# A change to a kernel

A Trainium2 kernel in raw Bass. Each change is traced through the code before it is run; then its result is given, and at the end why.

## The inputs

From the reference program:

~~~python
kernel_name = 'mk_adj_ffn_d4_adj_r2_d029d0'
~~~

The reference program's inputs, by name, type and shape:

~~~text
x: float32 [32, 256, 128]
adj: float32 [256, 256]
L0_gnn_W1: float32 [128, 128]
L0_gnn_b1: float32 [128]
L0_gnn_W2: float32 [128, 128]
L0_gnn_b2: float32 [128]
L0_ffn_gate_w: float32 [128, 8]
L0_ffn_gate_b: float32 [8]
L0_ffn_W1: float32 [8, 128, 256]
L0_ffn_b1: float32 [8, 256]
L0_ffn_W2: float32 [8, 256, 128]
L0_ffn_b2: float32 [8, 128]
L1_gnn_W1: float32 [256, 128]
L1_gnn_b1: float32 [256]
L1_gnn_g1: float32 [256]
L1_gnn_be1: float32 [256]
L1_gnn_W2: float32 [128, 256]
L1_gnn_b2: float32 [128]
L1_gnn_g2: float32 [128]
L1_gnn_be2: float32 [128]
L1_ffn_W_gat: float32 [128, 16]
L1_ffn_att_src: float32 [4, 4]
L1_ffn_att_dst: float32 [4, 4]
L1_ffn_b_gat: float32 [16]
L1_ffn_ln_gamma: float32 [16]
L1_ffn_ln_beta: float32 [16]
L1_ffn_W1: float32 [4, 128, 256]
L1_ffn_b1: float32 [4, 256]
L1_ffn_W2: float32 [4, 256, 128]
L1_ffn_b2: float32 [4, 128]
L1_ffn_edge_index: int32 [2, 524288]
L2_gnn_Wg0: float32 [128, 128]
L2_gnn_bg0: float32 [128]
L2_gnn_Wg1: float32 [128, 128]
L2_gnn_bg1: float32 [128]
L2_gnn_Wih: float32 [4, 512, 128]
L2_gnn_Whh: float32 [4, 512, 128]
L2_gnn_bih: float32 [4, 512]
L2_gnn_bhh: float32 [4, 512]
L2_ffn_router_w1: float32 [128, 64]
L2_ffn_router_b1: float32 [64]
L2_ffn_router_w2: float32 [64, 6]
L2_ffn_router_b2: float32 [6]
L2_ffn_expert_w1: float32 [6, 128, 128]
L2_ffn_expert_b1: float32 [6, 128]
L2_ffn_expert_w2: float32 [6, 128, 128]
L2_ffn_expert_b2: float32 [6, 128]
L2_ffn_expert_w3: float32 [6, 128, 128]
L2_ffn_expert_b3: float32 [6, 128]
L3_gnn_W_lin: float32 [128, 128]
L3_gnn_W_val: float32 [128, 128]
L3_gnn_a: float32 [4, 32]
L3_gnn_W_out: float32 [128, 128]
L3_gnn_src: int32 [256]
L3_gnn_dst: int32 [256]
L3_ffn_Wg: float32 [128, 8]
L3_ffn_bg: float32 [8]
L3_ffn_bias: float32 [8]
L3_ffn_W1: float32 [8, 128, 256]
L3_ffn_b1: float32 [8, 256]
L3_ffn_W2: float32 [8, 256, 128]
L3_ffn_b2: float32 [8, 128]
~~~

## The kernel

This version passes the check below. Parts that the changes do not touch are left out, as marked.

~~~python
from contextlib import ExitStack
import numpy as np
import concourse.bass as bass
from concourse import mybir
P = 128
B, N, D = 32, 256, 128
HALF = N // P
TOK = B * N
T = TOK // P
GRP = 4
NG = T // GRP
COLS = GRP * P
# ... lines 13 to 23 left out
    def __call__(self, ins, lag=0):
        self.free(ins)
        self.eng.wait_ge(self.sem, self.start + self.n - lag)
    def free(self, ins):
        self.n += 1
        ins.then_inc(self.sem, 1)
# ... lines 30 to 36 left out
    def sb(self, name, shape, dt=F32):
        return self.ctx.enter_context(self.nc.sbuf_tensor(f"{self.tag}_{name}", shape, dt))
    def ps(self, name, shape, dt=F32):
        return self.ctx.enter_context(self.nc.psum_tensor(f"{self.tag}_{name}", shape, dt))
    def sem(self, name):
        return self.nc.alloc_semaphore(name=f"{self.tag}_{name}")
    def sems(self, *names):
        return [self.sem(n) for n in names]
# ... lines 45 to 48 left out
def setup_constants(nc, g, s, adj):
    g.ident = s.sb("ident", [P, P])
    g.ones = s.sb("ones", [P, P])
# ... lines 52 to 59 left out
    with Scope(nc, "const") as c:
        (zeroed, made, loaded) = c.sems("zeroed", "made", "loaded")
        with nc.Block() as block:
# ... lines 63 to 67 left out
            def _(pool):
# ... lines 69 to 75 left out
                nc.gpsimd.affine_select(out=g.tile_lanes[:, :], in_=g.tile_lanes[:, :], compare_op=ALU.is_ge, fill=0.0,
                                        base=0, pattern=[[-8, BLOCK]], channel_multiplier=1).then_inc(zeroed, 1)
                nc.gpsimd.affine_select(out=g.expert_lanes[:, :, :], in_=g.expert_lanes[:, :, :], compare_op=ALU.not_equal, fill=1.0,
                                        base=0, pattern=[[0, BLOCK], [-1, 8]], channel_multiplier=1).then_inc(made, 1)
                nc.gpsimd.affine_select(out=g.ident[:, :], in_=g.ident[:, :], compare_op=ALU.not_equal, fill=1.0,
                                        base=0, pattern=[[-1, P]], channel_multiplier=1).then_inc(made, 1)
# ... lines 82 to 90 left out
                nc.gpsimd.affine_select(out=g.tile_lanes[:, :], in_=g.tile_lanes[:, :], compare_op=ALU.is_ge, fill=0.0,
                                        base=7, pattern=[[8, BLOCK]], channel_multiplier=-1).then_inc(made, 1)
# ... lines 93 to 102 left out
BLOCK = 16
# ... lines 104 to 126 left out
def layer_norm(nc, g, tag, xn, xnT, loads=(), rows=None, route=None, known=False):
# ... lines 128 to 131 left out
    with Scope(nc, tag) as s:
# ... lines 133 to 147 left out
        stats_done, aggr_done, std_done, dve_step, norm_ready, dve_xn, act_xn, transposed, copied, loaded = s.sems(
            "stats_done", "aggr_done", "std_done", "dve_step", "norm_ready", "dve_xn", "act_xn", "transposed", "copied", "loaded")
# ... lines 150 to 155 left out
        with nc.Block() as block:
# ... lines 157 to 166 left out
            if route is not None:
                @block.gpsimd
                def _(pool):
# ... lines 170 to 172 left out
                    for t in range(route.block):
                        at = t * (P + route.width)
# ... lines 175 to 198 left out
            def _(act):
# ... lines 200 to 203 left out
                for i in range(NG + behind + 3):
                    if i < NG:
                        if xn is None and i >= 2:
                            act.wait_ge(transposed, i - 1)
                        for k in on_act:
                            t = i * GRP + k
                            nc.scalar.activation(target(t), g.x[:, t, :], ACT.Identity, bias=nmr[:, t:t + 1],
                                                 scale=rstd[:, t:t + 1]).then_inc(act_xn, 1)
# ... lines 212 to 296 left out
def gates(nc, g, tag, E, kind, b2, logits=None, score_bias=None, scores=None, choice=None):
    with Scope(nc, tag) as s:
# ... lines 299 to 312 left out
        (dve_step, exp_in, exp_out, gate_ready, spread_mm, spread_done, gt_mm, gt_copied, bias_mm, bias_added) = s.sems(
            "dve_step", "exp_in", "exp_out", "gate_ready", "spread_mm", "spread_done", "gt_mm", "gt_copied", "bias_mm", "bias_added")
        with nc.Block() as block:
# ... lines 316 to 333 left out
            def _(act):
                act.wait_ge(spread_mm, 1)
                for t in range(BLOCK):
                    nc.scalar.activation(biases[:, t, :], pw[:, 0:D], ACT.Identity, bias=g.zero1[:, :],
                                         scale=g.tile_lanes[:, t:t + 1]).then_inc(spread_done, 1)
# ... lines 339 to 349 left out
            def _(dve):
# ... lines 351 to 370 left out
                else:
                    nc.vector.tensor_tensor(e2[:, :], m2[:, :], m1[:, :], ALU.subtract).then_inc(exp_in, 1)
# ... lines 373 to 388 left out
        py = s.ps("py", [P, 2, GRP, P])
# ... lines 390 to 450 left out
FIRST = 4
ROUND = 8388608.0
def slotted_experts(nc, g, tag, xnT, rows, choice, E, W1, b1, W2, CH, func, columns=(), last_layer=False, counted=None):
    sel1, sel2, w1, w2 = choice
    DENSE = T - SPARSE
    GROUPS = DENSE // GRP
# ... lines 457 to 462 left out
    with Scope(nc, tag) as s:
# ... lines 464 to 466 left out
        hs = s.sb("hs", [P, 4, CH, P])
# ... lines 468 to 472 left out
        both = s.sb("both", [P, E, SPARSE])
# ... lines 474 to 478 left out
        base = s.sb("base", [P, E])
# ... lines 480 to 487 left out
        py = s.ps("py", [P, 2, GRP, P])
# ... lines 489 to 503 left out
        with nc.Block() as block:
# ... lines 505 to 654 left out
            def _(dve):
# ... lines 656 to 764 left out
                turns, late = (GROUPS - FIRST) * E, 3
# ... lines 766 to 797 left out
def load_experts(nc, g, s, tag, W1, b1, W2, b2):
    E, _, H = W1.shape
    CH = H // P
# ... lines 801 to 825 left out
        py = s.ps("py", [P, 2, GRP, P])
# ... lines 827 to 894 left out
def transpose_blocks(nc, g, tag, jobs):
    with Scope(nc, tag) as s:
        tp = s.ps("tp", [P, 2, COLS])
        turned, copied = s.sems("turned", "copied")
        with nc.Block() as block:
# ... lines 900 to 907 left out
            def _(act):
                for n, (dst, src) in enumerate(jobs):
                    act.wait_ge(turned, n + 1)
                    q, p = dst.shape
                    nc.scalar.activation(dst, tp[0:q, n % 2, 0:p], ACT.Copy).then_inc(copied, 1)
# ... lines 913 to 953 left out
def linear_T(nc, g, tag, ins, W, outs, func, bias, stats=None):
    K, M = len(ins), len(outs)
# ... lines 956 to 990 left out
def to_tokens(nc, g, tag, inT, W, bias, dst, add=False, x_back=None):
# ... lines 992 to 1024 left out
def aggregate_into_x(nc, g, tag, src, M):
    with Scope(nc, tag) as s:
        acc = s.ps("acc", [P, 2, HALF, GRP, P])
        srcv = src[:, :, :].rearrange("p (b h) d -> p b h d", h=HALF)
        xv = g.x[:, :, :].rearrange("p (b h) d -> p b h d", h=HALF)
# ... lines 1030 to 1057 left out
def batch_norm(nc, g, tag, chunks, gamma, beta, func, stats, W=None, outs=None, bias=None, out_stats=None):
    M = len(chunks)
    with Scope(nc, tag) as s:
# ... lines 1061 to 1065 left out
        aggr_done, std_done, dve_step, affine_ready, applied, done, moved, counted = s.sems(
            "aggr_done", "std_done", "dve_step", "affine_ready", "applied", "done", "moved", "counted")
        with nc.Block() as block:
            @block.vector
            def _(dve):
# ... lines 1071 to 1077 left out
                nc.vector.tensor_tensor(sh[:, :], beta, sh[:, :], ALU.subtract).then_inc(affine_ready, 1)
# ... lines 1079 to 1094 left out
            def _(act):
# ... lines 1096 to 1098 left out
                for i in range(NG):
                    for m in range(M):
                        y = chunks[m][:, bass.ts(i, COLS)]
                        nc.scalar.activation(y, y, func, bias=sh[:, m:m + 1], scale=sc[:, m:m + 1]).then_inc(applied, 1)
# ... lines 1103 to 1126 left out
def normal_adjacency(nc, g, tag, AhT):
    with Scope(nc, tag) as s:
# ... lines 1129 to 1134 left out
        dve_step, deg_done, root_done, diag_done, row_done = s.sems("dve_step", "deg_done", "root_done", "diag_done", "row_done")
        with nc.Block() as block:
            @block.vector
            def _(dve):
# ... lines 1139 to 1147 left out
                dve.wait_ge(root_done, 1)
# ... lines 1149 to 1157 left out
            def _(act):
                act.wait_ge(deg_done, 1)
                nc.scalar.activation(dinv[:, :], dinv[:, :], ACT.Sqrt).then_inc(root_done, 1)
# ... lines 1161 to 1177 left out
        gates_mm, gates_act, cell_done, tanh_done, state_done, dve_step, xs_done = s.sems(
            "gates_mm", "gates_act", "cell_done", "tanh_done", "state_done", "dve_step", "xs_done")
# ... lines 1180 to 1309 left out
HEADS, EXP = 4, 4
HE = HEADS * EXP
ROWS = HE + HEADS
SUB = 8
SHIFT_ROOM = 70.0
def leaky(nc, link, out, z, slope=0.2):
# ... lines 1316 to 1355 left out
def collect_tops(nc, dve, link, out, src, chunks, each, us):
    at = [0] * chunks
    width = src.shape[1] // chunks
    for r in range(each // 8):
        got = []
        for c in range(chunks):
            if r > 0:
                dve.wait_ge(link.sem, at[c])
# ... lines 1364 to 1383 left out
class EdgeLists:
# ... lines 1385 to 1405 left out
        self.base = k.sb("base", [P, L2])
# ... lines 1407 to 1412 left out
        self.link = None
# ... lines 1414 to 1453 left out
        self.link = Chain(dve, self.step)
# ... lines 1455 to 1467 left out
    def program(self, dve):
        nc, g, t, link, step = self.nc, self.g, self.t, self.link, self.step
        tt, ts, stt = nc.vector.tensor_tensor, nc.vector.tensor_scalar, nc.vector.scalar_tensor_tensor
        C, L1, L2, R = t.C, t.L1, t.L2, t.R
        LAST = TOK - 1
# ... lines 1473 to 1575 left out
    ts = nc.vector.tensor_scalar
# ... lines 1577 to 1590 left out
def gat_scores(nc, g, tag, ph, att_src, att_dst, b_gat, ln_g, ln_b, scores, lstm):
    LAST = TOK - 1
# ... lines 1593 to 1598 left out
    with Scope(nc, tag) as s:
# ... lines 1600 to 1616 left out
        with Scope(nc, tag + "n") as n:
# ... lines 1618 to 1623 left out
            prod = n.sb("prod", [P, T, HEADS, EXP])
            nothing = n.sb("nothing", [P, ROWS])
# ... lines 1626 to 1703 left out
        with Scope(nc, tag + "r") as k:
# ... lines 1705 to 1715 left out
            prod = k.sb("prod", [P, 2, ROWS, T])
# ... lines 1717 to 1849 left out
        with Scope(nc, tag + "s") as k:
            PER = 24
# ... lines 1852 to 1873 left out
            (dve_step, ident_done, hot16_set, hot_set, turned_done, hotT_set, aims_done, z_set, w_set, msg_set, acc_done) = k.sems(
# ... lines 1875 to 1881 left out
            with nc.Block() as block:
# ... lines 1883 to 1895 left out
                def _(dve):
# ... lines 1897 to 1926 left out
                    for t in range(T):
# ... lines 1928 to 1931 left out
                        if t >= 2:
                            dve.wait_ge(w_set, t - 1)
# ... lines 1934 to 1936 left out
                        tt(z[:, b, :, :], z[:, b, :, :], aimed[:, b, :, HEADS:], ALU.subtract).then_inc(z_set, 1)
# ... lines 1938 to 1940 left out
                        dve.wait_ge(w_set, t + 1)
# ... lines 1942 to 1953 left out
                def _(act):
                    def turn(t):
                        b = t % 2
                        act.wait_ge(turned_done, t + 1)
                        if t >= 2:
                            act.wait_ge(aims_done, t - 1)
                        nc.scalar.activation(hotT[:, b, :, :].rearrange("p c e -> p (c e)"), turned[b][:, 0:DEEP * P],
                                             ACT.Copy).then_inc(hotT_set, 1)
                    def narrow(t):
                        b = t % 2
                        act.wait_ge(hot_set, t + 1)
                        if t >= 2:
                            act.wait_ge(turned_done, t - 1)
                        nc.scalar.activation(hot16[:, b, :, :], hot[:, t % HB, :, :], ACT.Copy).then_inc(hot16_set, 1)
# ... lines 1968 to 1972 left out
                    for t in range(T):
# ... lines 1974 to 1977 left out
                        nc.scalar.activation(msg[:, t % 2, :, HE:], z[:, t % 2, :, :], ACT.Exp).then_inc(w_set, 1)
# ... lines 1979 to 1983 left out
                def _(pe):
                    def turn(t):
# ... lines 1986 to 1991 left out
                        last.then_inc(turned_done, 1)
# ... lines 1993 to 2011 left out
                    for t in range(T):
# ... lines 2013 to 2020 left out
                        at = (t % PER) * ROWS
# ... lines 2022 to 2027 left out
        with Scope(nc, tag + "f") as f:
            num = f.sb("num", [P, T, HEADS, EXP])
            den = f.sb("den", [P, T, HEADS])
# ... lines 2031 to 2036 left out
            with nc.Block() as block:
# ... lines 2038 to 2048 left out
                def _(act):
                    for n, (dst, src) in enumerate(lstm.turns):
                        act.wait_ge(turned, n + 1)
                        nc.scalar.activation(dst, tp[:, n % 2, 0:P], ACT.Copy).then_inc(copied, 1)
                    act.wait_ge(root_in, 1)
                    nc.scalar.activation(v[:, :], v[:, :], ACT.Sqrt, bias=g.eps5[:, :], scale=1.0 / HE).then_inc(root_out, 1)
# ... lines 2055 to 2091 left out
def edge_attention(nc, g, tag, W_lin, W_val, a, W_out, src, dst):
# ... lines 2093 to 2095 left out
    with Scope(nc, tag) as s:
# ... lines 2097 to 2105 left out
        both = s.sb("both", [P, HALF, E])
# ... lines 2107 to 2110 left out
        with Scope(nc, tag + "i") as k:
# ... lines 2112 to 2120 left out
            loaded, zeroed, dve_step, hot_done, gathered, log_in, log_out, amat_loaded, place_done, sorted_done = k.sems(
                "loaded", "zeroed", "dve_step", "hot_done", "gathered", "log_in", "log_out", "amat_loaded", "place_done", "sorted_done")
            with nc.Block() as block:
                @block.sync
                def _(sp):
# ... lines 2126 to 2130 left out
                    sp.wait_ge(zeroed, 1)
# ... lines 2132 to 2135 left out
                def _(dve):
                    link = Chain(dve, dve_step)
                    nc.vector.memset(amat[:, :], 0.0).then_inc(zeroed, 1)
# ... lines 2139 to 2203 left out
        with Scope(nc, tag + "m") as k:
# ... lines 2205 to 2211 left out
            ps = k.ps("ps", [P, B, EC, HEADS])
# ... lines 2213 to 2215 left out
            (dve_step, leaky_done, dots_done, sc_done, turned, exp_in, exp_out, ex_turned, ex_copied, sum_done,
             loop_step) = k.sems("dve_step", "leaky_done", "dots_done", "sc_done", "turned", "exp_in", "exp_out",
                                 "ex_turned", "ex_copied", "sum_done", "loop_step")
            with nc.Block() as block:
                @block.vector
                def _(dve):
# ... lines 2222 to 2225 left out
                    dve.wait_ge(dots_done, 1)
# ... lines 2227 to 2232 left out
                    link(nc.vector.tensor_scalar(sT[:, :], pt[:, :], low[:, :], None, ALU.subtract))
# ... lines 2234 to 2237 left out
                    link(nc.vector.tensor_tensor(ex[:, :], sT[:, :], mx[:, :], ALU.subtract))
# ... lines 2239 to 2254 left out
                def _(pe):
# ... lines 2256 to 2259 left out
                    last.then_inc(dots_done, 1)
# ... lines 2261 to 2274 left out
        aggregate_T(nc, g, tag + "a2", vals, hot_e[:, 0, :, :], zT, ACT.Copy)
        to_tokens(nc, g, tag + "t1", zT, WT[:, 2, :], None, g.x, add=True)
LEVELS = 5
# ... lines 2278 to 2281 left out
def laplacian(nc, g, tag, Bm):
    with Scope(nc, tag) as s:
# ... lines 2284 to 2289 left out
        dve_step, deg_done, root_done, diag_done, row_done = s.sems("dve_step", "deg_done", "root_done", "diag_done", "row_done")
        with nc.Block() as block:
            @block.vector
            def _(dve):
# ... lines 2294 to 2299 left out
                dve.wait_ge(root_done, 1)
# ... lines 2301 to 2317 left out
                for h in range(HALF):
                    d = Bm[:, h, bass.ts(h, P)]
                    link(nc.vector.tensor_tensor(d, d, g.ident[:, :], ALU.subtract))
            @block.scalar
            def _(act):
                act.wait_ge(deg_done, 1)
                nc.scalar.activation(dinv[:, :], dinv[:, :], ACT.Sqrt).then_inc(root_done, 1)
            @block.tensor
            def _(pe):
                pe.wait_ge(diag_done, HALF)
                for h in range(HALF):
                    last = nc.tensor.matmul(drow[:, bass.ts(h, P)], g.ones[:, :], tmp[:, h, 0:P], start=True, stop=True)
                last.then_inc(row_done, 1)
STEP_ROOM, STRIP_ROOM = (1.0, 1.4), 2.6
LOADING = 6
def tridiagonalise(nc, g, tag, Bm, As, VV, dL, eL, lists):
    STRIP = 32
    LAST = N - 2
    starts = list(range(0, LAST, STRIP))
    with Scope(nc, tag) as s:
        below = s.sb("below", [P, HALF, N])
        eye = s.sb("eye", [P, HALF, N])
        Z = s.sb("Z", [P, 2, HALF, 2 + 2 * STRIP])
        Zs = s.sb("Zs", [P, HALF, 2 * STRIP])
        ZT = s.sb("ZT", [2 * STRIP, 2, N])
        ya = s.sb("ya", [P, HALF, N, 2])
        junk = s.sb("junk", [P, 2, HALF, 2 * STRIP])
        corr = s.sb("corr", [P, HALF])
        y = s.sb("y", [P, HALF])
# ... lines 2347 to 2352 stand in the diff
        KV = s.sb("KV", [P, N])
        KK = s.sb("KK", [P, N])
        VA = s.sb("VA", [P, N])
# ... lines 2356 to 2362 stand in the diff
        own = s.ps("own", [P, 512])
        prod = s.ps("prod", [P, 512])
        late = s.ps("late", [P, 512])
# ... lines 2366 to 2376 stand in the diff
            return i // STRIP
        with nc.Block() as block:
            @block.gpsimd
            def _(pool):
                for m in (below, eye):
                    nc.gpsimd.memset(m[:, :, :], 1.0).then_inc(zeroed, 1)
                pool.wait_ge(zeroed, 2)
                for m, op in ((below, ALU.is_gt), (eye, ALU.is_equal)):
                    nc.gpsimd.affine_select(out=m[:, :, :], in_=m[:, :, :], compare_op=op, fill=0.0, base=0,
                                            pattern=[[P, HALF], [-1, N]], channel_multiplier=1).then_inc(masks, 1)
                lists.constants(pool)
                pool.wait_ge(lists.filled, 16)
                pool.wait_ge(lists.pos_done, 1)
                for j in range(SPLIT):
                    pool.wait_ge(w_set, LAST - SPLIT + j + 1)
                    scatter_edge(nc, g, pool, j)
            @block.sync
            def _(sp):
                lists.loads(sp)
                lists.stores(sp)
                sp.wait_ge(g.x_loaded, 32)
            @block.vector
            def _(dve):
                tt, ts, stt = nc.vector.tensor_tensor, nc.vector.tensor_scalar, nc.vector.scalar_tensor_tensor
                link = Chain(dve, dve_step)
                lists.begin(dve)
                dve.wait_ge(masks, 2)
                link.free(nc.vector.memset(VV[:, :, :], 0.0))
                link.free(nc.vector.memset(ya[:, :, :, :], 0.0))
                link.free(nc.vector.memset(NB[:, :], 0.0))
                link.free(nc.vector.memset(pick[:, :, :], 0.0))
                link.free(nc.vector.tensor_copy(As[:, :, :], Bm[:, :, :]))
                link(tt(Z[:, 0, :, 0], Bm[:, :, 0], below[:, :, 0], ALU.mult))
                dve.sem_inc(x_set, 1)
                dve.sem_inc(init, 1)
                def column(h, r, b, J):
                    pairs = Z[:, b, h, 1:1 + 2 * J].rearrange("p (j t) -> p j t", t=2)
                    by_row = own[:, 1:1 + 2 * J].rearrange("p (j t) -> p j t", t=2)[:, :, ::-1]
                    return nc.vector.tensor_tensor_reduce(
                        out=junk[:, 0, h, 0:2 * J].rearrange("p (j t) -> p j t", t=2), in0=pairs, in1=by_row, scale=1.0,
                        scalar=As[:, h, r:r + 1], op0=ALU.mult, op1=ALU.add, accum_out=ya[:, h, r, 1:2])
                def keep_vectors(i, k, b):
                    n = i + 1 - k * STRIP
                    link(ts(moved[:, 0:n], ZF[:, k * STRIP:i + 1], -1.0, 1.0, ALU.mult, ALU.add))
                    for h, top in ((0, min(n, P - 1 - k * STRIP)), (1, n)):
# ... lines 2422 to 2443 stand in the diff
                            by_dot = dots[:, 1:1 + 2 * J].rearrange("p (j t) -> p j t", t=2)[:, :, ::-1]
                            link.free(nc.vector.tensor_tensor_reduce(
                                out=junk[:, 1, h, 0:2 * J].rearrange("p (j t) -> p j t", t=2), in0=pairs, in1=by_dot, scale=1.0,
# ... lines 2447 to 2453 stand in the diff
                    if J > 0:
                        for h in hs:
                            link.free(column(h, r, b, J))
                    else:
                        link.free(nc.vector.tensor_copy(ya[:, h0:, r, 1], As[:, h0:, r]))
# ... lines 2459 to 2517 stand in the diff
                        if k > 0:
                            dve.wait_ge(turned_done, k)
                        link(nc.vector.tensor_copy(Zs[:, nh[0]:, :].rearrange("p h (j t) -> p h j t", t=2),
                                                   Z[:, b, nh[0]:, 1:1 + 2 * STRIP].rearrange("p h (j t) -> p h j t", t=2)[:, :, :, ::-1]))
                        dve.sem_inc(swapped, 1)
                        keep_vectors(i, k, b)
                        lists.fill(STRIP_ROOM, i)
                        dve.wait_ge(rank_done, k + 1)
                        c0 = nh[0] * P
                        for m in nh:
                            link.free(tt(As[:, m, c0:], As[:, m, c0:], rank[:, m, c0:], ALU.add))
                        dve.wait_ge(dve_step, link.n)
                        dve.sem_inc(applied, 1)
                    elif i >= LOADING:
                        lists.fill(STEP_ROOM[1 - h0], i)
                keep_vectors(LAST - 1, strip_of(LAST - 1), strip_of(LAST - 1) % 2)
                J, b = LAST % STRIP, strip_of(LAST) % 2
                dve.wait_ge(own_done, LAST + 1)
                link.free(column(1, N - 1, b, J))
                link.free(ts(NB[:, LAST:LAST + 1], own[:, 0:1], -1.0, None, ALU.mult))
                dve.wait_ge(va_kept, LAST)
                dve.wait_ge(dve_step, link.n)
                link.free(tt(pick[:, :, 1:N], ya[:, :, 1:N, 1], eye[:, :, 1:N], ALU.mult))
                link(tt(pick[:, :, 0:1], Bm[:, :, 0:1], eye[:, :, 0:1], ALU.mult))
                dve.sem_inc(picked, 1)
                span = slice(0, LAST)
                link.free(tt(KV[:, span], KV[:, span], VA[:, span], ALU.mult))
                link(tt(V1[:, span], V1[:, span], V1[:, span], ALU.mult))
                link(tt(KK[:, span], KK[:, span], V1[:, span], ALU.mult))
                link(tt(KV[:, span], KV[:, span], KK[:, span], ALU.add))
                dve.wait_ge(diag_done, 1)
                link.free(nc.vector.tensor_copy(dL[:, 0, :], diag_row[:, :]))
                link(ts(eL[:, 0, :], NB[:, :], -1.0, None, ALU.mult))
                link(stt(dL[:, 0, 1:N - 1], KV[:, span], 2.0, dL[:, 0, 1:N - 1], ALU.mult, ALU.add))
                lists.drain(LAST)
            @block.tensor
            def _(pe):
                pe.wait_ge(init, 1)
                for i in range(LAST):
                    b, J, hs = strip_of(i) % 2, i % STRIP, halves(i)
                    r, h1 = i + 1, (i + 1) // P
                    pe.wait_ge(x_set, i + 1)
                    if J == 0 and i > 0:
                        pe.wait_ge(applied, strip_of(i))
                    nc.tensor.matmul(prod[:, hs[0]:hs[0] + 1], As[:, hs[0], bass.ts(hs[0], P)], Z[:, b, hs[0], 0:1], start=True,
                                     stop=(hs[0] == 1))
                    pe.wait_ge(w_set, i)
                    for h in hs:
                        last = nc.tensor.matmul(dots[:, 0:1 + 2 * J], Z[:, b, h, 0:1].to_broadcast([P, P]), Z[:, b, h, 0:1 + 2 * J],
                                                start=(h == hs[0]), stop=(h == 1))
                    last.then_inc(dots_done, 1)
                    if i == lists.num_at + 1:
                        lists.lane_starts(pe)
                    last = nc.tensor.matmul(own[:, 0:1 + 2 * J], eye[:, h1, r:r + 1].to_broadcast([P, P]), Z[:, b, h1, 0:1 + 2 * J],
# ... lines 2572 to 2586 stand in the diff
                    if J == STRIP - 1 and i + 1 < LAST:
                        k = strip_of(i)
                        nh = halves(i + 1)
                        pe.wait_ge(swapped, k + 1)
                        if k > 0:
                            pe.wait_ge(turned_kept, k)
                        for h in nh:
                            nc.tensor.transpose(turned[:, 0, bass.ts(h, P)], Z[:, b, h, 1:1 + 2 * STRIP], g.ident[:, :])
                            last = nc.tensor.transpose(turned[:, 1, bass.ts(h, P)], Zs[:, h, :], g.ident[:, :])
                        last.then_inc(turned_done, 1)
                        pe.wait_ge(turned_kept, k + 1)
                        c0 = nh[0] * P
                        for m in nh:
                            last = nc.tensor.matmul(rank[:, m, c0:], ZT[:, 1, bass.ts(m, P)], ZT[:, 0, c0:], start=True, stop=True)
                        last.then_inc(rank_done, 1)
                J, b = LAST % STRIP, strip_of(LAST) % 2
                pe.wait_ge(x_set, LAST + 1)
                pe.wait_ge(w_set, LAST)
                nc.tensor.matmul(own[:, 0:1 + 2 * J], eye[:, 1, N - 1:N].to_broadcast([P, P]), Z[:, b, 1, 0:1 + 2 * J],
                                 start=True, stop=True).then_inc(own_done, 1)
                pe.wait_ge(picked, 1)
                for h in range(HALF):
                    last = nc.tensor.matmul(diag_row[:, :], g.ones[:, :], pick[:, h, :], start=(h == 0), stop=(h == 1))
                last.then_inc(diag_done, 1)
            @block.scalar
            def _(act):
                for i in range(LAST):
                    act.wait_ge(dots_done, i + 1)
                    nc.scalar.activation(w["root"], dots[:, 0:1], ACT.Sqrt).then_inc(root_done, 1)
# ... lines 2616 to 2621 stand in the diff
                    nc.scalar.activation(VA[:, i:i + 1], late[:, 1:2], ACT.Copy).then_inc(va_kept, 1)
                    J, k = i % STRIP, strip_of(i)
                    if J == STRIP - 1 and i + 1 < LAST:
                        c0 = halves(i + 1)[0] * P
                        act.wait_ge(turned_done, k + 1)
                        nc.scalar.activation(ZT[:, :, c0:], turned[:, :, c0:], ACT.Copy).then_inc(turned_kept, 1)
def apply_reflections(nc, g, tag, VV, X):
    SQUARINGS = 7
    with Scope(nc, tag) as s:
        VT = s.sb("VT", [P, HALF, N])
        L = s.sb("L", [P, HALF, P])
        LT = s.sb("LT", [P, HALF, P])
        R = s.sb("R", [P, HALF, P])
        low = s.sb("low", [P, P])
        G = s.sb("G", [P, HALF, P])
        tmp = s.sb("tmp", [P, HALF, P])
        tau = s.sb("tau", [P, HALF])
        ntau = s.sb("ntau", [P, HALF])
        W = s.sb("W", [P, N])
        pa = s.ps("pa", [P, 512])
        pb = s.ps("pb", [P, 512])
        pc = s.ps("pc", [P, 512])
        transpose_blocks(nc, g, tag + "t", [(VT[:, b, bass.ts(a, P)], VV[:, a, bass.ts(b, P)]) for a in range(HALF) for b in range(HALF)])
        mm_done, dve_step, low_done, ready = s.sems("mm_done", "dve_step", "low_done", "ready")
        with nc.Block() as block:
            @block.gpsimd
            def _(pool):
                nc.gpsimd.affine_select(out=low[:, :], in_=g.ones[:, :], compare_op=ALU.is_gt, fill=0.0, base=0,
# ... lines 2650 to 2730 left out
def tridiagonal_rows(nc, g, tag, dL, eL):
    with Scope(nc, tag) as s:
        rho = s.sb("rho", [P, N])
        (dve_step,) = s.sems("dve_step")
# ... lines 2735 to 2749 left out
def eigenvalues(nc, g, tag, dL, eL, lam):
    H = P // 2
    PER = N // H
    W = PER * POINTS
    M = N // 2
# ... lines 2755 to 2761 left out
    with Scope(nc, tag) as s:
# ... lines 2763 to 2785 left out
        ps = s.sb("ps", [P, W])
# ... lines 2787 to 2799 left out
         under_set, total_done) = s.sems("dve_step", "kk_done", "coeffs_set", "shifts_set", "scaled", "rows", "a_rows", "signed",
# ... lines 2801 to 2804 left out
        with nc.Block() as block:
# ... lines 2806 to 2817 left out
            def _(act):
# ... lines 2819 to 2823 left out
                for turn in range(PASSES):
# ... lines 2825 to 2827 left out
                    nc.scalar.activation(sg[:, 0:2, :], m[:, (turn * nruns) % 2, 1, :].unsqueeze(1).to_broadcast([P, 2, W]), ACT.Sign,
                                         scale=2.0 ** 60, bias=tiny[:, :]).then_inc(signed, 1)
                    coefficients(turn, 1, 0, RUNS[1])
                    for n, (c, a, b) in enumerate(groups):
                        act.wait_ge(rows, turn * (M - 1) + top[n] - 1)
                        nc.scalar.activation(sg[:, first[c] + a + 1:first[c] + b + 1, :],
                                             m[:, (turn * nruns + c) % 2, a + 2:b + 2, :], ACT.Sign,
                                             scale=2.0 ** 60, bias=tiny[:, :]).then_inc(signed, 1)
# ... lines 2836 to 2856 left out
            def _(dve):
# ... lines 2858 to 2889 left out
                for turn in range(PASSES):
# ... lines 2891 to 2897 left out
                    base, groups0 = turn * (M - 1), turn * (len(groups) + 1)
# ... lines 2899 to 2905 left out
                    for c, n in enumerate(RUNS):
                        buf = (turn * nruns + c) % 2
                        link.free(ts(u[:, first[c] % 2, :], m[:, buf, 0, :], nn[:, first[c]:first[c] + 1], None, ALU.mult))
                        for i in range(n):
                            k = first[c] + i
                            dve.wait_ge(a_rows, base + k)
                            if i > 0:
                                dve.wait_ge(rows, base + k - 1)
# ... lines 2914 to 2926 left out
                        dve.wait_ge(rows, base + first[c] + n - 1)
# ... lines 2928 to 2972 left out
def eigenvectors(nc, g, tag, dL, eL, lam, V, W1, loads):
# ... lines 2974 to 2978 left out
    with Scope(nc, tag) as s:
# ... lines 2980 to 3013 left out
        summed, centred, squared, std_set, rstd_set, xn_set, x_turned, xT_set, xw_done, x_set, loaded = s.sems(
            "summed", "centred", "squared", "std_set", "rstd_set", "xn_set", "x_turned", "xT_set", "xw_done", "x_set", "loaded")
        FROM = 10
        PER = T // 4
# ... lines 3018 to 3021 left out
        last = s.sb("last", [P, PAIRS])
# ... lines 3023 to 3034 left out
         norm_out) = s.sems("dve_step", "pivot_step", "squares", "ne2_set", "nl_set", "filled", "top_in", "top_out", "rte_in",
                            "rte_out", "root_in", "root_out", "norm_in", "norm_out")
        with nc.Block() as block:
# ... lines 3038 to 3053 left out
            def _(pe):
                pe.wait_ge(top_in, 1)
                nc.tensor.matmul(psum_top[:, :], g.ones[:, :], top[:, :], start=True, stop=True).then_inc(top_out, 1)
                pe.wait_ge(loaded, 16 * len(loads))
                for i in range(NG):
# ... lines 3059 to 3065 left out
                    if i >= 2:
                        pe.wait_ge(x_set, i - 1)
# ... lines 3068 to 3076 left out
            def _(act):
                def roots(k):
# ... lines 3079 to 3081 left out
                    nc.scalar.activation(v["root"], v["sq0"], ACT.Sqrt, bias=g.ones[:, 0:1]).then_inc(root_out, 1)
                act.wait_ge(nl_set, 1)
                for L in range(L5):
                    for c in range(HALF):
                        for a, d in enumerate((dL[:, L, :], dL[:, L, ::-1])):
                            nc.scalar.activation(q[:, :, a, L, c], d, ACT.Identity, scale=LARGE, bias=nl[:, c:c + 1]).then_inc(filled, 1)
                def normal_rows(i):
                    for t in range(i * GRP, (i + 1) * GRP):
                        nc.scalar.activation(g.x[:, t, :], g.x[:, t, :], ACT.Identity, bias=nmr[:, t:t + 1],
                                             scale=rstd[:, t:t + 1]).then_inc(xn_set, 1)
                def keep_turned(i):
# ... lines 3093 to 3095 left out
                    nc.scalar.activation(xT[:, i % 2, :], tp[:, i % 2, :], ACT.Copy).then_inc(xT_set, 1)
                def keep_product(i):
                    act.wait_ge(xw_done, i + 1)
                    nc.scalar.activation(g.x[:, bass.ts(i, GRP), :], xw[:, i % 2, :, :], ACT.Copy).then_inc(x_set, 1)
                for k in range(SWEEPS):
# ... lines 3101 to 3107 left out
                    if k == 5:
                        act.wait_ge(summed, T)
                        nc.scalar.activation(nmean[:, :], total[:, :], ACT.Copy, scale=-1.0 / D).then_inc(centred, 1)
# ... lines 3111 to 3117 left out
                    if k == 9:
                        act.wait_ge(squared, T)
                        nc.scalar.activation(std[:, :], spread2[:, :], ACT.Sqrt, bias=g.eps5[:, :], scale=1.0 / D).then_inc(std_set, 1)
# ... lines 3121 to 3132 left out
                act.wait_ge(x_set, NG)
# ... lines 3134 to 3340 left out
        mm_done, copied, dve_step = s.sems("mm_done", "copied", "dve_step")
# ... lines 3342 to 3406 left out
def laplacian_vectors(nc, g, tag, U, UT, x_in, W1_in):
    with Scope(nc, tag) as s:
# ... lines 3409 to 3411 left out
        dL = s.sb("dL", [P, LEVELS, N])
        eL = s.sb("eL", [P, LEVELS, N])
        lam = s.sb("lam", [P, HALF])
        with Scope(nc, "eg") as e:
# ... lines 3416 to 3418 left out
            with Scope(nc, tag + "_t") as inner:
                As = inner.sb("As", [P, HALF, N])
# ... lines 3421 to 3605 left out
~~~

## The check

Each version is built for the chip and then run in the instruction-level simulator with its race detector on. The run must end, and the outputs must be finite and agree with the reference within bounds. A version can fail by a data race, a semaphore race, a deadlock, NaN or inf, wrong values, a read of memory that it has not written, or a refusal by the build. The simulator fills memory that was never written with NaN and refuses most reads of bytes that still belong to an earlier tile.

## Change 1, to the kernel above

~~~diff
--- before.py
+++ after.py
@@ -2347,6 +2347,10 @@
         yn = s.sb("yn", [P, HALF])
         base = s.sb("base", [P, HALF])
         still = s.sb("still", [P, HALF])
+        xb = s.sb("xb", [P, HALF])
+        xv = s.sb("xv", [P, HALF])
+        yb = s.sb("yb", [P, HALF])
+        vn = s.sb("vn", [P, HALF])
         vm = s.sb("vm", [P, HALF])
         NB = s.sb("NB", [P, N])
         V1 = s.sb("V1", [P, N])
@@ -2356,7 +2360,7 @@
         ZF = s.sb("ZF", [P, N])
         moved = s.sb("moved", [P, STRIP])
         pick = s.sb("pick", [P, HALF, N])
-        names = ["sgn", "ax", "ns", "root", "den", "nk", "nkh", "knk", "c1"]
+        names = ["sgn", "ax", "ns", "root", "den", "nk", "nkh", "vy"]
         row = s.sb("row", [P, len(names)])
         w = {n: row[:, k:k + 1] for k, n in enumerate(names)}
         dots = s.ps("dots", [P, 512])
@@ -2366,11 +2370,12 @@
         turned = s.ps("turned", [2 * STRIP, 2, N])
         rank = s.ps("rank", [P, HALF, N])
         diag_row = s.ps("diag_row", [P, N])
-        (masks, zeroed, init, dve_step, act_step, x_set, w_set, dots_done, own_done, prod_done, root_done, ya_set, v_set, nk_set,
+        (masks, zeroed, init, dve_step, act_step, x_set, w_set, dots_done, own_done, prod_done, root_done, v_set, nk_set,
          y_set, late_done, va_kept, swapped, turned_done, turned_kept, rank_done, applied, picked, diag_done) = s.sems(
             "masks", "zeroed", "init", "dve_step", "act_step", "x_set", "w_set", "dots_done", "own_done", "prod_done", "root_done",
-            "ya_set", "v_set", "nk_set", "y_set", "late_done", "va_kept", "swapped", "turned_done", "turned_kept", "rank_done",
+            "v_set", "nk_set", "y_set", "late_done", "va_kept", "swapped", "turned_done", "turned_kept", "rank_done",
             "applied", "picked", "diag_done")
+        ya_set = s.sems("ya_set0", "ya_set1")
         def halves(i):
             return (0, 1) if i + 1 < P else (1,)
         def strip_of(i):
@@ -2422,22 +2427,21 @@
                         if top > 0:
                             link.free(tt(VV[:, h, k * STRIP:k * STRIP + top], Z[:, b, h, 1:2 * top:2], moved[:, 0:top], ALU.mult))
                     dve.wait_ge(dve_step, link.n)
-                def current_times_x(i, J, h0, r, corr_at):
-                    if h0 == 0:
-                        dve.wait_ge(prod_done, i + 1)
+                def current_times_x(h, J, r, corr_at):
                     if J > 0:
                         dve.wait_ge(dve_step, corr_at)
-                        ins = tt(ya[:, h0:, r, 0], prod[:, h0:HALF], corr[:, h0:], ALU.add)
-                    else:
-                        ins = nc.vector.tensor_copy(ya[:, h0:, r, 0], prod[:, h0:HALF])
-                    ins.then_inc(ya_set, 1)
+                        return tt(ya[:, h, r, 0:1], prod[:, h:h + 1], corr[:, h:h + 1], ALU.add)
+                    return nc.vector.tensor_copy(ya[:, h, r, 0:1], prod[:, h:h + 1])
                 for i in range(LAST):
                     k, J, hs = strip_of(i), i % STRIP, halves(i)
                     b, nb_next = k % 2, strip_of(i + 1) % 2
                     h0, r = hs[0], i + 1
                     x, v, wv = (Z[:, b, h0:, n] for n in (0, 1 + 2 * J, 2 + 2 * J))
                     at = slice(i, i + 1)
-                    dve.wait_ge(root_done, i + 1)
+                    dve.wait_ge(x_set, i + 1)
+                    link.free(tt(xb[:, h0:], x, below[:, h0:, r], ALU.mult))
+                    xb_at = link.n
+                    dve.wait_ge(dots_done, i + 1)
                     if J > 0:
                         for h in hs:
                             pairs = Z[:, b, h, 1:1 + 2 * J].rearrange("p (j t) -> p j t", t=2)
@@ -2447,7 +2451,11 @@
                                 scalar=0.0, op0=ALU.mult, op1=ALU.add, accum_out=corr[:, h:h + 1]))
                     corr_at = link.n
                     link.free(ts(ZF[:, at], dots[:, 0:1], 1e-30, None, ALU.is_lt))
-                    zf_at = link.n
+                    dve.wait_ge(dve_step, link.n)
+                    link.free(stt(w["ns"], ZF[:, at], 1e30, dots[:, 0:1], ALU.mult, ALU.add))
+                    ns_at = link.n
+                    if h0 == 1:
+                        current_times_x(1, J, r, corr_at).then_inc(ya_set[1], 1)
                     dve.wait_ge(own_done, i + 1)
                     link.free(ts(w["sgn"], own[:, 0:1], 0.0, 2.0, ALU.is_ge, ALU.mult))
                     sgn_at = link.n
@@ -2459,59 +2467,56 @@
                     column_at = link.n
                     dve.wait_ge(dve_step, sgn_at)
                     link.free(stt(w["ax"], w["sgn"], -1.0, own[:, 0:1], ALU.add, ALU.mult))
-                    link.free(stt(w["ns"], ZF[:, at], 1e30, dots[:, 0:1], ALU.mult, ALU.add))
-                    ns_at = link.n
+                    ax_at = link.n
+                    dve.wait_ge(root_done, i + 1)
                     link.free(stt(NB[:, at], w["sgn"], -1.0, w["root"], ALU.add, ALU.mult))
                     nb_at = link.n
-                    if h0 == 1:
-                        current_times_x(i, J, h0, r, corr_at)
-                    dve.wait_ge(dve_step, ns_at)
+                    dve.wait_ge(dve_step, ax_at)
                     link.free(ts(w["den"], w["root"], w["ax"], w["ns"], ALU.mult, ALU.add))
                     den_at = link.n
                     dve.wait_ge(dve_step, nb_at)
                     stt(v, eye[:, h0:, r], NB[:, at], x, ALU.mult, ALU.add).then_inc(v_set, 1)
                     link.free(tt(V1[:, at], own[:, 0:1], NB[:, at], ALU.add))
                     v1_at = link.n
+                    if h0 == 0:
+                        dve.wait_ge(prod_done, 2 * i + 1)
+                        current_times_x(0, J, r, corr_at).then_inc(ya_set[0], 1)
                     dve.wait_ge(dve_step, den_at)
                     if i > 0:
-                        dve.wait_ge(act_step, 2 * i)
+                        dve.wait_ge(act_step, 3 * i)
                     nc.vector.reciprocal(w["nk"], w["den"]).then_inc(nk_set, 1)
+                    if h0 == 0:
+                        dve.wait_ge(prod_done, 2 * i + 2)
+                        current_times_x(1, J, r, corr_at).then_inc(ya_set[1], 1)
                     link.free(stt(still[:, h0:], ya[:, h0:, r, 1], ZF[:, at], below[:, h0:, r], ALU.mult, ALU.mult))
                     still_at = link.n
+                    dve.wait_ge(dve_step, v1_at)
+                    link.free(ts(xv[:, h0:], xb[:, h0:], V1[:, at], None, ALU.mult))
+                    xv_at = link.n
+                    for h in hs:
+                        dve.wait_ge(ya_set[h], i + 1)
+                    stt(y[:, h0:], ya[:, h0:, r, 1], NB[:, at], ya[:, h0:, r, 0], ALU.mult, ALU.add).then_inc(y_set, 1)
+                    link.free(stt(yb[:, h0:], ya[:, h0:, r, 0], V1[:, at], below[:, h0:, r], ALU.mult, ALU.mult))
+                    yb_at = link.n
                     dve.wait_ge(nk_set, i + 1)
-                    dve.wait_ge(dve_step, v1_at)
+                    dve.wait_ge(dve_step, xv_at)
+                    link.free(ts(vm[:, h0:], xv[:, h0:], w["nk"], w["nk"], ALU.mult, ALU.mult))
+                    vm_at = link.n
+                    dve.wait_ge(dve_step, yb_at)
+                    link.free(stt(base[:, h0:], yb[:, h0:], w["nk"], still[:, h0:], ALU.mult, ALU.subtract))
+                    base_at = link.n
                     link.free(stt(KV[:, at], w["nk"], -1.0, V1[:, at], ALU.mult, ALU.mult))
-                    kv_at = link.n
-                    if h0 == 0:
-                        dve.wait_ge(dve_step, kv_at)
-                        link.free(stt(w["knk"], KV[:, at], -1.0, w["nk"], ALU.mult, ALU.mult))
-                        dve.wait_ge(dve_step, link.n)
-                        dve.wait_ge(v_set, i + 1)
-                        link.free(stt(vm[:, h0:], v, w["knk"], below[:, h0:, r], ALU.mult, ALU.mult))
-                        current_times_x(i, J, h0, r, corr_at)
-                    dve.wait_ge(ya_set, i + 1)
-                    stt(y[:, h0:], ya[:, h0:, r, 1], NB[:, at], ya[:, h0:, r, 0], ALU.mult, ALU.add).then_inc(y_set, 1)
-                    dve.wait_ge(dve_step, kv_at)
-                    link.free(stt(base[:, h0:], ya[:, h0:, r, 0], KV[:, at], below[:, h0:, r], ALU.mult, ALU.mult))
-                    base_at = link.n
-                    if h0 == 1:
-                        link.free(stt(w["knk"], KV[:, at], -1.0, w["nk"], ALU.mult, ALU.mult))
-                        dve.wait_ge(dve_step, link.n)
-                        dve.wait_ge(v_set, i + 1)
-                        link.free(stt(vm[:, h0:], v, w["knk"], below[:, h0:, r], ALU.mult, ALU.mult))
                     dve.wait_ge(dve_step, base_at)
-                    link.free(tt(base[:, h0:], base[:, h0:], still[:, h0:], ALU.add))
-                    dve.wait_ge(dve_step, link.n)
                     dve.wait_ge(late_done, i + 1)
                     if J == STRIP - 1 and k > 0:
                         dve.wait_ge(turned_done, k)
-                    stt(Z[:, nb_next, h0:, 0], vm[:, h0:], late[:, 0:1], base[:, h0:], ALU.mult, ALU.add).then_inc(x_set, 1)
-                    link.free(tt(w["c1"], late[:, 1:2], NB[:, at], ALU.mult))
+                    stt(Z[:, nb_next, h0:, 0], vm[:, h0:], late[:, 0:1], base[:, h0:], ALU.mult, ALU.subtract).then_inc(x_set, 1)
+                    link.free(stt(w["vy"], NB[:, at], late[:, 1:2], late[:, 0:1], ALU.mult, ALU.add))
+                    vy_at = link.n
                     dve.wait_ge(dve_step, link.n)
-                    dve.wait_ge(act_step, 2 * (i + 1))
-                    link.free(ts(KK[:, at], late[:, 0:1], w["c1"], w["nkh"], ALU.add, ALU.mult))
-                    dve.wait_ge(dve_step, link.n)
-                    stt(wv, v, KK[:, at], yn[:, h0:], ALU.mult, ALU.subtract).then_inc(w_set, 1)
+                    dve.wait_ge(act_step, 3 * (i + 1))
+                    stt(wv, vn[:, h0:], w["vy"], yn[:, h0:], ALU.mult, ALU.subtract).then_inc(w_set, 1)
+                    link.free(tt(KK[:, at], w["vy"], w["nkh"], ALU.mult))
                     if J == STRIP - 1 and i + 1 < LAST:
                         nh = halves(i + 1)
                         dve.wait_ge(w_set, i + 1)
@@ -2572,15 +2577,16 @@
                                             start=True, stop=True)
                     last.then_inc(own_done, 1)
                     if hs == (0, 1):
-                        nc.tensor.matmul(prod[:, 0:1], As[:, 1, 0:P], Z[:, b, 1, 0:1], start=False, stop=True)
+                        nc.tensor.matmul(prod[:, 0:1], As[:, 1, 0:P], Z[:, b, 1, 0:1], start=False,
+                                         stop=True).then_inc(prod_done, 1)
                         for h in hs:
                             last = nc.tensor.matmul(prod[:, 1:2], As[:, h, P:N], Z[:, b, h, 0:1], start=(h == 0), stop=(h == 1))
                         last.then_inc(prod_done, 1)
-                    pe.wait_ge(ya_set, i + 1)
                     pe.wait_ge(v_set, i + 1)
                     if i > 0:
                         pe.wait_ge(va_kept, i)
                     for h in hs:
+                        pe.wait_ge(ya_set[h], i + 1)
                         last = nc.tensor.matmul(late[:, 0:2], Z[:, b, h, 1 + 2 * J:2 + 2 * J].to_broadcast([P, P]), ya[:, h, r, :],
                                                 start=(h == hs[0]), stop=(h == 1))
                     last.then_inc(late_done, 1)
@@ -2616,6 +2622,10 @@
                     h0 = halves(i)[0]
                     act.wait_ge(nk_set, i + 1)
                     nc.scalar.activation(w["nkh"], w["nk"], ACT.Square, scale=0.5 ** 0.5).then_inc(act_step, 1)
+                    act.wait_ge(act_step, 3 * i + 1)
+                    act.wait_ge(v_set, i + 1)
+                    nc.scalar.activation(vn[:, h0:], Z[:, strip_of(i) % 2, h0:, 1 + 2 * (i % STRIP)], ACT.Copy,
+                                         scale=w["nkh"]).then_inc(act_step, 1)
                     act.wait_ge(y_set, i + 1)
                     nc.scalar.activation(yn[:, h0:], y[:, h0:], ACT.Copy, scale=w["nk"]).then_inc(act_step, 1)
                     act.wait_ge(w_set, i + 1)
~~~

### Trace

1. Hunks in order.
 - Adds SBUF tiles `xb`, `xv`, `yb`, `vn`, each [P, 2].
 - `names` loses `knk` and `c1` and gains `vy`.
 - The single `ya_set` becomes a list of two semaphores.
 - `current_times_x` handles one half and no longer waits or increments.
 - DVE loop head: `root_done` gives way to `x_set`, then `dots_done`; `xb` is new; `ns` and the h0=1 product move up.
 - DVE loop body: `root_done` moves before `NB`; `prod_done` waits are 2i+1 and 2i+2; `act_step` counts 3 per trip; `xv`, `yb`, `vm`, `base`, `vy`, `wv` and `KK` are rewritten.
 - PE: `prod_done` is also incremented after the column-0 matmul, and there is a `ya_set[h]` wait per half.
 - ACT: an added `vn` copy, with waits on `act_step` 3i+1 and `v_set`.

2. Space and names. The data grow by 32 bytes a partition less one row column. The printed lines have no remaining use of `knk` or `c1`. `ya_set` is indexed at every printed use.

3. Counts. For i=0..126, `hs` is (0, 1), so `prod_done` gains two per trip: at i=0 the waits are 1 and 2, at i=126 they are 253 and 254. From i=127 no code increments or waits on it. `ya_set[1]` gains one on every trip, so its wait i+1 is met to i=253. `ya_set[0]` gains one to i=126 and is waited for only while h=0 is in `hs`. `act_step` gains `nkh`, `vn`, `yn`: before `vn` it is 3i+1, after `yn` it is 3i+3, and the DVE waits 3i and 3(i+1) fit.

4. Can the new order deadlock? At i=0, `x_set` is 1 from the setup. PE runs prod 0, dots, own, prod 0 again, then prod 1, without needing any DVE result of this trip. DVE reaches `v_set`, `ya_set[0]`, `nk_set` and `ya_set[1]`; PE then completes late. ACT needs `nk_set`, `v_set` and `y_set`, all issued before the DVE waits for `late_done`. No cycle appears at i=0, 127 or 253.

5. Is the algebra kept? Old `base` was -nk·V1·ya0·below + still. The new one is yb·nk - still, its negative, and the final op subtracts it. Old `vm` was v·nk²·V1·below. The mask `below` is zero where `eye` is one, so x may replace v: xb·V1·nk·nk. Old w was v·KK - yn with KK = vy·nkh; the new vn·vy - yn has vn = v·nkh. The values agree.

6. Are same-engine reads covered? `xv` waits for v1_at, later than xb_at. `ns` waits for the `ZF` count. `den` waits for ax_at, later than ns_at, after `root_done`. `vm` waits for xv_at and `nk_set`. `base` waits for yb_at, later than still_at. `y` reads column 1 of `ya`, whose count lies below v1_at. The Z write waits for base_at, which covers vm_at. `wv` waits for the `vy` count and `act_step`. These close.

7. Can ACT overwrite something still being read? `vn` at trip i+1 follows ACT's own wait for `w_set` i+1, which marks the previous `wv` read done. `nkh` at i+1 needs `nk_set` i+2, and its DVE step waits on a `den_at` beyond `KK`. `root` at i+1 needs `dots_done` i+2, and PE first waits for an `x_set` that comes after `den`. `nk` is guarded by `act_step` 3i. The new ACT operands are SBUF, with a [P,1] scale like the one `yn` uses.

8. Does dropping the DVE wait for `v_set` expose v? PE waits for `v_set` before late, and DVE waits for `late_done` before the next trip. PE's late also reads column 1 of `ya`; v itself was issued after the nb_at wait, which covers column_at. Closed.

9. Who reads bank `dots`, and when? It is [P, 512] fp32, which is 2048 bytes, one full bank. ACT does `act.wait_ge(dots_done, i + 1)` and then Sqrt of `dots[:, 0:1]`, incrementing `root_done`. Before the change DVE waited for `root_done` i+1 before touching the bank. After it, DVE does `dve.wait_ge(dots_done, i + 1)`. At i=0 it runs `ts(ZF[:, at], dots[:, 0:1], ...)` and then `ns`; at i=5 it first runs two reduces over `dots[:, 1:11]`. The `root_done` wait now stands only before `NB`, after all these reads. One PE increment therefore releases ACT and DVE onto the same bank and all four quadrants, with nothing between them. The Trainium skill's PSUM page says any two different engines on one bank and quadrant at once collide, ScalarE read against VectorE read included, same bytes or not.

10. Is there an ordering elsewhere in the trip? `x_set` i+1 and `w_set` i precede both. DVE's `own_done` wait follows its dots reads and says nothing of ACT. None closes it. By contrast, the `late` bank stays separated: ACT reads `late[:, 1:2]` only after `w_set` i+1, when the DVE reads of it are complete.

11. Bank `prod` has the same question. For h0=0, DVE waits for `prod_done` 2i+1, given by the last column-0 matmul, and reads `prod[:, 0:1]`. PE goes straight on to two matmuls into `prod[:, 1:2]` of the same bank, signalled only by 2i+2. The bytes differ and the column-0 data survive the new start flag, which clears bits only. Still, a PE write and a DVE read of one bank are unordered. DVE usually arrives later, after `den` and `v`, but that is timing alone. For h0=1 the sole prod matmul precedes `dots_done` on PE, so that read is fine.

12. Weighing. The arithmetic, counts and buffer reuse hold. Two bank separations are lost: `dots` between ACT and DVE on every trip from the first, started by one common semaphore, and `prod` between PE and DVE while h0=0. The dots pair is met first and is likely to overlap in time. The doubt is whether the detector reports two reads, or distinct columns, of one bank; if it does not, the version would pass. The forecast is a PSUM bank conflict at `dots` in the first trip.

Verdict before the run: it fails with a data race (chance of passing: 42 in 100).

### Result

The version failed with a data race.

~~~text
PsumBankConflict: PSUM bank conflict (core 0): Activation READ(l0g_tri_dots) and the earlier DVE READ(l0g_tri_dots) both use PSUM bank 1, partitions 0-31, and nothing orders them: the earlier instruction is DVE instruction #34 and engine Activation is only synchronized with DVE instructions through #32.
Prior Instruction I-576 : DVE TensorScalarPtr wait:S[l0g_tri_dots_done]>=1 out=[dt.float32@l0g_tri_ZF_set:[[256, 128], [1, 1]]] in=[dt.float32@l0g_tri_dots_set:[[512, 128], [1, 1]], 0.000000000000000000000000000001] op0=AluOpType.is_lt reverse0=False op1=AluOpType.bypass reverse1=False apply_transpose=False is_tensor_scalar_addr=False is_scalar_tensor_tensor=False is_tensor_tensor_scan=False negate_second_output=False  update:S[l0g_tri_dve_step]++1
Current Instruction I-16692 : ACT Activation wait:S[l0g_tri_dots_done]>=1 out=[dt.float32@l0g_tri_row_set+3:[[8, 128], [1, 1]]] in=[dt.float32@l0g_tri_dots_set:[[512, 128], [1, 1]], 0, 1, 0] func=ActivationFunctionType.Sqrt  update:S[l0g_tri_root_done]++1
~~~

## Trying a fix

Step 9 found it: ACT's Sqrt, I-16692, and DVE #34, the `ZF` read I-576, both wait for `dots_done` 1 and use bank 1, partitions 0-31; ACT is ordered only through DVE #32. Step 11's `prod` overlap is mended too.

~~~diff
--- before.py
+++ after.py
@@ -2442,5 +2442,5 @@
                     link.free(tt(xb[:, h0:], x, below[:, h0:, r], ALU.mult))
                     xb_at = link.n
-                    dve.wait_ge(dots_done, i + 1)
+                    dve.wait_ge(root_done, i + 1)
                     if J > 0:
                         for h in hs:
@@ -2480,5 +2480,5 @@
                     v1_at = link.n
                     if h0 == 0:
-                        dve.wait_ge(prod_done, 2 * i + 1)
+                        dve.wait_ge(prod_done, 2 * i + 2)
                         current_times_x(0, J, r, corr_at).then_inc(ya_set[0], 1)
                     dve.wait_ge(dve_step, den_at)
~~~

DVE now reads `dots` only after ACT's Sqrt, and `prod` only after the trip's last `prod` matmul. Both counts are reached without a DVE result of the same trip, so neither wait closes a cycle. The later waits become redundant and harmless; no space is added. What remains is a second fault hidden behind the first, in the new `vn` or `ya_set` ordering, which the recounted waits do not show. Chance of passing: 87 in 100.

The patched version passed the check.

The run confirms that the patched version passes; it was not run on a chip. It cures `dots` and, by the code, `prod`, and gives up two overlaps of DVE work: the reduces, `ZF`, `ns` and the other DVE work from there up to `NB` beside ACT's Sqrt, and the first product and the `nk` reciprocal beside the column-1 matmuls. The `prod` line was not tested alone, so its need is not proven by a run. The try's claim that `prod_done` needs no DVE result of the same trip rests on the body of `lists.lane_starts(pe)`, which is left out and which PE runs before `own` on one trip; the run ended, so no deadlock came of it there. The printed lines show no other place to mend.

## Why change 1 failed

Two different engines may not use one PSUM bank and quadrant unordered, two reads included. The check applies this rule, and the Trainium skill's PSUM page states it for the chip: overlapping ScalarE and VectorE reads of one bank and quadrant raised an error there and mostly returned wrong data, less of it for smaller reads. A chip is exposed to both whenever the two reads meet. Before the change, `root_done` at the head of DVE's trip protected `dots`, and the single `prod_done` after the last matmul protected `prod`.

The trace in hindsight. The forecast was right. Step 9 decided it, and step 10 looked for another order and found none; both hold. Step 1 is wrong in one phrase: `current_times_x` still waits for `corr_at` when `J > 0`, and lost only its `prod_done` wait; nothing in the verdict turns on it. The result settles step 12's doubt whether the detector reports two reads: it does, on the first trip.

Step 11's second fault, for i=0 to 126, follows from the code, but the failing run stopped without showing it. The patched version closes it with the wait for 2i+2 before the first product, so the passing run does not say whether the check would have reported it.

To carry over. When an engine's wait on another reader's completion is replaced by a wait on the producer, check every PSUM bank that both engines then read: read against read in one bank and quadrant still needs an order. When a matmul group is signalled in parts, check that the part still being written is in another bank or quadrant from the part being read, or that a wait orders the two.
